# A change to a kernel

A Trainium2 kernel in raw Bass. Each change is traced through the code before it is run; then its result is given, and at the end why.

## The inputs

From the reference program:

~~~python
kernel_name = 'mk_prb_d2_jaxref_r4_50a30c'
~~~

The reference program's inputs, by name, type and shape:

~~~text
L0_attn_x: float32 [1, 4096, 256]
L0_attn_w_qkv: float32 [768, 256]
L0_attn_w_out: float32 [256, 256]
L0_attn_b_out: float32 [256]
L0_attn_proj: float32 [8, 32, 128]
L0_ffn_weight: float32 [256, 256]
L0_ffn_bias: float32 [256]
L1_attn_Wq: float32 [256, 256]
L1_attn_bq: float32 [256]
L1_attn_Wk: float32 [256, 256]
L1_attn_bk: float32 [256]
L1_attn_Wv: float32 [256, 256]
L1_attn_bv: float32 [256]
L1_attn_Wo: float32 [256, 256]
L1_attn_bo: float32 [256]
L1_attn_W1: float32 [256, 1024]
L1_attn_b1: float32 [1024]
L1_attn_W2: float32 [1024, 256]
L1_attn_b2: float32 [256]
L1_attn_g1: float32 [256]
L1_attn_beta1: float32 [256]
L1_attn_g2: float32 [256]
L1_attn_beta2: float32 [256]
L1_ffn_Wfc_s: float32 [256, 1024]
L1_ffn_bfc_s: float32 [1024]
L1_ffn_Wproj_s: float32 [1024, 256]
L1_ffn_bproj_s: float32 [256]
L1_ffn_Wr: float32 [256, 8]
L1_ffn_Wfc: float32 [8, 256, 1024]
L1_ffn_bfc: float32 [8, 1024]
L1_ffn_Wproj: float32 [8, 1024, 256]
L1_ffn_bproj: float32 [8, 256]
~~~

## The kernel

This version passes the check below. Parts that the changes do not touch are left out, as marked.

~~~python
from contextlib import ExitStack
import concourse.bass as bass
from concourse import mybir
f32 = mybir.dt.float32
bf16 = mybir.dt.bfloat16
u32 = mybir.dt.uint32
ALU = mybir.AluOpType
ACT = mybir.ActivationFunctionType
AX = mybir.AxisListType
P = 128
N_TOK = 4096
D = 256
DC = D // P
BLK = 512
NB = N_TOK // BLK
TPB = BLK // P
EPS = 1e-5
H0, HD0, F0 = 8, 32, 128
WIN = 32
# ... lines 20 to 25 left out
Q_PART = (0, 0, 1, 1, 0, 2)
# ... lines 27 to 30 left out
HID = 1024
HC = HID // P
NE = 8
NT = N_TOK // P
TOPK = 2
ET = 256
ESUB = ET // P
NTILE = (N_TOK * TOPK + NE * (ET - 1)) // ET
SLOTS = NTILE * ET
EBUF = 3
def semaphores(nc, ctx, phase, names):
    return {n: ctx.enter_context(nc.semaphore(f"{phase}_{n}")) for n in names.split()}
class Chain:
    def __init__(self, eng, sem):
        self.eng, self.sem, self.base, self.n = eng, sem, 0, 0
    def step(self, ins):
        self.n += 1
        ins.then_inc(self.sem, 1)
        self.eng.wait_ge(self.sem, self.base + self.n)
    def mark(self, ins):
        self.n += 1
        ins.then_inc(self.sem, 1)
def wait_alone(eng, sem, value, spare):
    eng.wait_ge(sem, value)
    eng.sem_inc(spare, 1)
def start_at_one(eng, *sems):
    for s in sems:
        eng.sem_inc(s, 1)
def bcast(ap, n):
    return ap.unsqueeze(len(ap.shape)).to_broadcast(list(ap.shape) + [n])
BANKS = 4
# ... lines 62 to 65 left out
def front(nc, io, scr, LG):
    with ExitStack() as ctx:
        def sb(name, shape, dt=f32):
            return ctx.enter_context(nc.sbuf_tensor("f_" + name, shape, dt))
        S = semaphores(nc, ctx, "f", "x_load x2_load tab_load wq_load pj_load wr_load w_load ident_ok consts pchain zero_ok "
                 "p_fill p_drain x_fill x_drain f_fill f_drain w_fill w_drain b_fill b_drain g_fill g_drain c_fill c_drain "
                 "wd_fill wd_drain chain0 chain1 chain2 chainf chainw rstd0_in rstd0_out rstd1_in rstd1_out rstd2_out pool1 "
                 "xn_ready xd_ready feat xb_ready den_ready xn1_ready z_ready rot_ready hi_ready r1_ready mid_ready lo_ready "
                 "wq_ready bias_ok store_t store_p store_v store_r store_x store_z spare")
        ident = sb("ident", [P, P])
        winmask = sb("winmask", [P, P])
        ones32 = sb("ones32", [P, HD0])
        mhalf = sb("mhalf", [P, TPB])
# ... lines 79 to 111 left out
        attT = sb("attT", [P, DC, BLK])
        X2 = sb("X2", [P, TPB, D])
        XN1 = sb("XN1", [P, TPB, D])
        Z = sb("Z", [P, TPB, D])
        xn1T = sb("xn1T", [P, DC, BLK])
        zT = sb("zT", [P, DC, BLK])
# ... lines 118 to 135 left out
        W = ctx.enter_context(nc.psum_tensor("f_W", [P, 2, BLK], f32))
        G = ctx.enter_context(nc.psum_tensor("f_G", [P, 2, BLK], f32))
# ... lines 138 to 146 left out
        block = ctx.enter_context(nc.Block())
        @block.sync
        def _(sp):
            def rows(t, i):
                return t[bass.ds(i * BLK, BLK), :].rearrange("(t p) c -> p t c", p=P)
# ... lines 152 to 212 left out
        def _(pool):
# ... lines 214 to 228 left out
            c.step(G_.affine_select(out=wv3, in_=wv3, compare_op=ALU.is_ge, fill=0.0,
                                    base=WIN - 1, pattern=[[WIN, P // WIN], [0, WIN]], channel_multiplier=-1))
# ... lines 231 to 260 left out
                        G_.tensor_tensor(bias0[:, 0, :], bias0[:, 0, :], bias0[:, 1, :], ALU.add).then_inc(S["bias_ok"], 1)
# ... lines 262 to 277 left out
        def _(act):
            A = nc.scalar
# ... lines 280 to 286 left out
            for it in range(ROUNDS):
# ... lines 288 to 303 left out
                if b is not None:
                    act.wait_ge(S["rstd2_out"], 2 * b + 2)
                    at_least(act, S["store_x"], b * 16)
                    for t in range(TPB):
                        A.activation(XN1[:, t, :], X2[:, t, :], ACT.Identity, bias=mr1[:, t:t + 1],
                                     scale=rstd1[:, t:t + 1]).then_inc(S["xn1_ready"], 1)
# ... lines 310 to 330 left out
                if b is not None:
# ... lines 332 to 337 left out
                    for k in range(DC):
                        act.wait_ge(S["b_fill"], b * NB_ + DC + k + 1)
                        A.activation(zT[:, k, :], G[:, k, :], ACT.Identity,
                                     bias=be1c[:, k:k + 1], scale=g1c[:, k:k + 1]).then_inc(S["b_drain"], 1)
# ... lines 342 to 346 left out
        def _(dve):
# ... lines 348 to 368 left out
                wait_alone(dve, c.sem, c.base + c.n, S["spare"])
# ... lines 370 to 427 left out
            def turn(d, m):
                dve.wait_ge(S["c_fill"], d * NC + m + 1)
                if m == 0:
                    dve.wait_ge(S["tab_load"], 16 * (d + 1))
                    at_least(dve, S["lo_ready"], d * 4)
                n, odd = m // 2, m % 2
                bank = G[:, m % 2, :]
                to = rs if odd else rc
                V.scalar_tensor_tensor(to[:, 2 * n, :], bank, bqk[:, m:m + 1], tab[:, odd, :], ALU.add, ALU.mult)
                V.scalar_tensor_tensor(to[:, 2 * n + 1, :], bank, bqk[:, m:m + 1], tab[:, 1 - odd, :],
                                       ALU.add, ALU.mult).then_inc(S["c_drain"], 1)
# ... lines 439 to 447 left out
            for it in range(ROUNDS):
# ... lines 449 to 470 left out
                if p is not None:
                    quantise(p)
                    if it == 0:
                        dve.wait_ge(S["wr_load"], 16)
                        dve.wait_ge(S["xd_ready"], 1)
                        w1 = wraw[:].rearrange("p c n -> p (c n)")
# ... lines 477 to 485 left out
        def _(pe):
            T = nc.tensor
            def transposes(bank, src, k):
                for t in range(TPB):
                    last = T.transpose(bank[:, t * P:(t + 1) * P], src[:, t, k * P:(k + 1) * P], ident[:])
                return last
# ... lines 492 to 660 left out
    def dram(name, shape, dt=f32):
# ... lines 662 to 668 left out
ROUTE_STEPS = (1, 2, 4, 8, 16)
def route(nc, io, LG, share, slot, owner):
    with ExitStack() as ctx:
        def sb(name, shape, dt=f32):
            return ctx.enter_context(nc.sbuf_tensor("r_" + name, shape, dt))
        S = semaphores(nc, ctx, "r", "tri_ok pchain both_ok counted chain num_load gate_in gate_out")
# ... lines 675 to 690 left out
        ps = ctx.enter_context(nc.psum_tensor("r_ps", [P, 2, BLK], f32))
        block = ctx.enter_context(nc.Block())
        flat = lambda t: t[:].rearrange("p t e -> p (t e)")
        @block.sync
        def _(sp):
            sp.dma_start(flat(idxkey), io["idxkey"].partition_broadcast(P)).then_inc(S["num_load"], 16)
            sp.dma_start(flat(num), io["tilenum"].partition_broadcast(P)).then_inc(S["num_load"], 16)
        @block.scalar
        def _(act):
            act.wait_ge(S["gate_in"], 1)
            nc.scalar.activation(gt[1][:], gt[0][:], ACT.Exp).then_inc(S["gate_out"], 1)
        @block.gpsimd
        def _(pool):
            nc.gpsimd.memset(tri[:], 1.0).then_inc(S["pchain"], 1)
            pool.wait_ge(S["pchain"], 1)
            nc.gpsimd.affine_select(out=tri[:], in_=tri[:], compare_op=ALU.is_gt, fill=0.0, base=0,
                                    pattern=[[1, P]], channel_multiplier=-1).then_inc(S["tri_ok"], 1)
            nc.gpsimd.memset(ones[:], 1.0).then_inc(S["tri_ok"], 1)
        @block.tensor
        def _(pe):
            pe.wait_ge(S["tri_ok"], 2)
            pe.wait_ge(S["both_ok"], 1)
            nc.tensor.matmul(ps[:, 0, 0:NT * NE], tri[:], flat(both), start=True, stop=True).then_inc(S["counted"], 1)
            nc.tensor.matmul(ps[:, 1, 0:NT * NE], ones[:], flat(both), start=True, stop=True).then_inc(S["counted"], 1)
        @block.vector
        def _(dve):
# ... lines 717 to 747 left out
            spare = run[1 - len(ROUTE_STEPS) % 2]
# ... lines 749 to 782 left out
SOFT_SCALE = float(HD1) ** -0.5
# ... lines 784 to 787 left out
def attention(nc, io, scr, slot):
    with ExitStack() as ctx:
        def sb(name, shape, dt=f32):
            return ctx.enter_context(nc.sbuf_tensor("a_" + name, shape, dt))
        def pb(name, shape, dt=f32):
            return ctx.enter_context(nc.psum_tensor("a_" + name, shape, dt))
        S = semaphores(nc, ctx, "a", "first load0 load1 ones_ok ident_ok pchain chain qk_done exp_done av_done o_copied "
                 "mp_full mp_free negmax_ready negmaxT_copied negmax_load "
                 "normed att_store row_load0 row_load1 row_store0 row_store1 spare")
        load = (S["load0"], S["load1"])
        LOADS = (NB + 1) * len(Q_PART) + 1
# ... lines 799 to 820 left out
        block = ctx.enter_context(nc.Block())
        @block.gpsimd
        def _(pool):
# ... lines 824 to 829 left out
            nc.gpsimd.affine_select(out=identf[:], in_=identf[:], compare_op=ALU.not_equal, fill=1.0,
                                    base=0, pattern=[[-1, P]], channel_multiplier=1).then_inc(S["pchain"], 1)
            pool.wait_ge(S["pchain"], 3)
            nc.gpsimd.tensor_copy(identb[:], identf[:]).then_inc(S["ident_ok"], 1)
# ... lines 834 to 848 left out
        def _(sp):
# ... lines 850 to 864 left out
            def load_group(G):
                early = S["first"] if G == 0 else load[G % 2]
# ... lines 867 to 900 left out
        def _(pe):
            T = nc.tensor
            def room(e):
                pe.wait_ge(S["mp_free"], e + 1)
# ... lines 905 to 911 left out
            def negmax_transpose(e, slot, n):
                room(e)
                wait_alone(pe, S["negmax_ready"], n + 1, S["spare"])
                T.transpose(negT_ps(slot), negparts[:].rearrange("p r c -> p (r c)"), identb[:]).then_inc(S["mp_full"], 1)
# ... lines 916 to 921 left out
            def score(n, j, b, c):
                u, h = c // HG, c % HG
                pe.wait_ge(S["exp_done"], n * CHUNKS + freed_by(c) + 1 + EXPS)
                T.matmul(ST[:, bank_of(c), :], KS[j][:, h, u * P:(u + 1) * P],
                         QS[j][:, bass.ds((b * HG + h) * BLK, BLK)], start=True, stop=True).then_inc(S["qk_done"], 1)
# ... lines 927 to 967 left out
            pe.wait_ge(S["ident_ok"], 1)
# ... lines 969 to 973 left out
            pe.wait_ge(load[0], (LOADS - FIRST) * 16)
# ... lines 975 to 977 left out
            for G in range(NG):
# ... lines 979 to 981 left out
                if not last:
                    pe.wait_ge(load[1 - j], (LOADS * ((G + 1) // 2 + 1) - (0 if G % 2 == 0 else FIRST)) * 16)
# ... lines 984 to 988 left out
        def _(act):
            act.sem_inc(S["exp_done"], EXPS)
            act.sem_inc(S["av_done"], KT)
            act.sem_inc(S["o_copied"], 1)
            def exp(n, c):
# ... lines 994 to 999 left out
                nc.scalar.activation(PT[:, c % RING, :], ST[:, bank_of(c), :], ACT.Exp,
                                     scale=SOFT_SCALE).then_inc(S["exp_done"], 1)
            def one_block(n, more):
# ... lines 1003 to 1009 left out
                nc.scalar.copy(OS[:], OT[:]).then_inc(S["o_copied"], 1)
# ... lines 1011 to 1016 left out
        def _(dve):
# ... lines 1018 to 1020 left out
            dve.sem_inc(S["mp_free"], 2)
            def maximum(e, slot, x):
                dve.wait_ge(S["mp_full"], e + 1)
                V.reduce_max(MX[:, x:x + 1], MP[:, slot, :, :].rearrange("p a n -> p (a n)"), AX.X).then_inc(S["mp_free"], 1)
# ... lines 1025 to 1030 left out
            def spread(n, e, slot, after):
# ... lines 1032 to 1034 left out
                V.tensor_copy(negT[:], negT_ps(slot)).then_inc(S["negmaxT_copied"], 1)
                dve.wait_ge(S["negmaxT_copied"], n + 1)
                dve.sem_inc(S["mp_free"], 1)
            def normalise(n, e, slot):
                dve.wait_ge(S["mp_full"], e + 1)
                o4 = MP[:, slot, 0, :].rearrange("p (t h e) -> p t h e", t=TPB, h=HG)
                c.step(V.reciprocal(rd[:], o4[:, :, :, HD1]))
                dve.wait_ge(S["att_store"], n * 16 + 1)
                V.tensor_tensor(AO[:].rearrange("p t (h e) -> p t h e", h=HG), o4[:, :, :, 0:HD1],
                                bcast(rd[:], HD1), ALU.mult).then_inc(S["normed"], 1)
                dve.wait_ge(S["normed"], n + 1 + 1)
                dve.sem_inc(S["mp_free"], 1)
            def one_block(n, more1, more2):
                c.base, c.n, k = FIRST + n * STEPS, 0, 0
# ... lines 1049 to 1058 left out
                            k += 1
                        if x == 2 * TURN_OUT:
                            normalise(n, first + k, (HEAD_EVENTS + k) % 2)
                            k += 1
                        if x == 2 * TURN_MAX and more1:
                            spread(n + 1, first + k, (HEAD_EVENTS + k) % 2, True)
                            k += 1
            for x in range(PAIRS):
                maximum(x, x % 2, x)
            shifts(0, PAIRS - 1)
            spread(0, PAIRS, PAIRS % 2, False)
            for x in range(LEAD):
                maximum(PAIRS + 1 + x, (PAIRS + 1 + x) % 2, x)
            assert c.n == FIRST
            with dve.Fori(0, NG * NB - 2) as n:
                one_block(n, True, True)
                assert c.n == STEPS
            n = NG * NB - 2
            one_block(n, True, False)
            one_block(n + 1, False, False)
# ... lines 1079 to 1267 stand in the diff
        S = semaphores(nc, ctx, "e", "load0 load1 load2 ident_ok pchain turned rows_ready up_done hid_ready "
                 "down_done y_ready store0 store1 store2 spare")
        load = (S["load0"], S["load1"], S["load2"])
        store = (S["store0"], S["store1"], S["store2"])
        ident = sb("ident", [P, P])
        WF = [sb(f"WF{j}", [P, DC, HID]) for j in range(EBUF)]
        WP = [sb(f"WP{j}", [P, HC, D]) for j in range(EBUF)]
        BF = [sb(f"BF{j}", [P, HC]) for j in range(EBUF)]
        BP = [sb(f"BP{j}", [P, D]) for j in range(EBUF)]
        XS = [sb(f"XS{j}", [P, ESUB, D]) for j in range(EBUF)]
        xT = [sb(f"xT{j}", [P, DC, ET]) for j in range(EBUF)]
        hT = [sb(f"hT{j}", [P, HC, ET]) for j in range(EBUF)]
        Y = [sb(f"Y{j}", [P, ESUB, D]) for j in range(EBUF)]
        UPB = 4
        UP = ctx.enter_context(nc.psum_tensor("e_up", [P, UPB, BLK], f32))
        DN = ctx.enter_context(nc.psum_tensor("e_dn", [P, ESUB, BLK], f32))
        TP = ctx.enter_context(nc.psum_tensor("e_tp", [P, BLK], f32))
        LOADS = 5
        ROUNDS = NTILE // EBUF
        assert ROUNDS * EBUF == NTILE
        block = ctx.enter_context(nc.Block())
        @block.gpsimd
        def _(pool):
            nc.gpsimd.memset(ident[:], 0.0).then_inc(S["pchain"], 1)
# ... lines 1292 to 1297 stand in the diff
            def fetch(j, n):
                e = sp.value_load(owner[0:1, bass.ds(n, 1)], min_val=0, max_val=NE - 1)
                one = bass.ds(e, 1)
                sp.dma_start(XS[j][:], scr["xs"][bass.ds(n * ET, ET), :].rearrange(
                    "(t p) c -> p t c", p=P)).then_inc(load[j], 16)
                sp.dma_start(WF[j][:], io["Wfc"][one, :, :].rearrange("o (c p) n -> p (o c) n", p=P)).then_inc(load[j], 16)
                sp.dma_start(BF[j][:], io["bfc"][:, one, :].rearrange("p o c -> p (o c)")).then_inc(load[j], 16)
                sp.dma_start(WP[j][:], io["Wproj"][one, :, :].rearrange("o (c p) n -> p (o c) n", p=P)).then_inc(load[j], 16)
                sp.dma_start(BP[j][:], io["bproj"][one, :].rearrange("o n -> (o n)").partition_broadcast(P)).then_inc(load[j], 16)
            def put(j, n):
                sp.dma_start(scr["ys"][bass.ds(n * ET, ET), :].rearrange("(t p) c -> p t c", p=P),
                             Y[j][:]).then_inc(store[j], 16)
            for j in range(EBUF):
                fetch(j, j)
            with sp.Fori(0, ROUNDS - 1) as g:
                for j in range(EBUF):
                    n = g * EBUF + j
                    sp.wait_ge(S["y_ready"], (n + 1) * ESUB + 1)
                    put(j, n)
                    fetch(j, n + EBUF)
            for j in range(EBUF):
                n = (ROUNDS - 1) * EBUF + j
                sp.wait_ge(S["y_ready"], (n + 1) * ESUB + 1)
                put(j, n)
            for j in range(EBUF):
                sp.wait_ge(store[j], ROUNDS * 16 + 1)
        @block.tensor
        def _(pe):
            T = nc.tensor
            def turn(j, n):
                pe.wait_ge(S["rows_ready"], n + 1)
                for t in range(ESUB):
                    for k in range(DC):
                        last = T.transpose(TP[:, k * ET + t * P:k * ET + (t + 1) * P], XS[j][:, t, k * P:(k + 1) * P], ident[:])
                last.then_inc(S["turned"], 1)
            def up(j, n, m):
                u = n * HC + m
                pe.wait_ge(S["hid_ready"], u + 1)
                for k in range(DC):
                    last = T.matmul(UP[:, m % UPB, 0:ET], WF[j][:, k, m * P:(m + 1) * P], xT[j][:, k, :],
                                    start=k == 0, stop=k == DC - 1)
                last.then_inc(S["up_done"], 1)
            def down(j, n, m):
                pe.wait_ge(S["hid_ready"], n * HC + m + 1 + UPB)
                for t in range(ESUB):
                    if m == 0:
                        pe.wait_ge(S["y_ready"], n * ESUB + 1)
                    last = T.matmul(DN[:, t, 0:D], hT[j][:, m, t * P:(t + 1) * P], WP[j][:, m, :],
                                    start=m == 0, stop=m == HC - 1)
                    if m == HC - 1:
                        last.then_inc(S["down_done"], 1)
# ... lines 1349 to 1359 left out
            pe.wait_ge(S["ident_ok"], 1)
            pe.wait_ge(load[0], LOADS * 16)
            turn(0, 0)
            pe.wait_ge(S["rows_ready"], 2)
            up(0, 0, 0)
            with pe.Fori(0, ROUNDS - 1) as g:
                for j in range(EBUF):
                    nxt = (j + 1) % EBUF
                    tile(j, g * EBUF + j, (load[nxt], (g + 1 + (j + 1) // EBUF) * LOADS * 16, nxt))
            for j in range(EBUF):
                n = (ROUNDS - 1) * EBUF + j
                tile(j, n, (load[j + 1], ROUNDS * LOADS * 16, j + 1) if j + 1 < EBUF else None)
        @block.scalar
        def _(act):
            act.sem_inc(S["hid_ready"], UPB)
            with act.Fori(0, ROUNDS) as g:
                for j in range(EBUF):
                    act.wait_ge(load[j], (g + 1) * LOADS * 16)
                    for m in range(HC):
                        act.wait_ge(S["up_done"], (g * EBUF + j) * HC + m + 1)
                        nc.scalar.activation(hT[j][:, m, :], UP[:, m % UPB, 0:ET], ACT.Gelu_apprx_tanh,
                                             bias=BF[j][:, m:m + 1]).then_inc(S["hid_ready"], 1)
        @block.vector
        def _(dve):
            V = nc.vector
            dve.sem_inc(S["rows_ready"], 1)
            def spread(j, n):
                dve.wait_ge(S["turned"], n + 1)
                V.tensor_copy(xT[j][:].rearrange("p c n -> p (c n)"), TP[:]).then_inc(S["rows_ready"], 1)
            def finish(j, n, g):
                for t in range(ESUB):
                    dve.wait_ge(S["down_done"], n * ESUB + t + 1)
                    if t == 0:
                        dve.wait_ge(store[j], g * 16 + 1)
                    V.tensor_tensor(Y[j][:, t, :], DN[:, t, 0:D], BP[j][:], ALU.add).then_inc(S["y_ready"], 1)
            spread(0, 0)
            with dve.Fori(0, ROUNDS - 1) as g:
                for j in range(EBUF):
                    spread((j + 1) % EBUF, g * EBUF + j + 1)
                    finish(j, g * EBUF + j, g)
            for j in range(EBUF):
                n = (ROUNDS - 1) * EBUF + j
# ... lines 1402 to 1489 stand in the diff
        share = ctx.enter_context(nc.sbuf_tensor("g_share", [P, TOPK, NT], f32))
        slot = ctx.enter_context(nc.sbuf_tensor("g_slot", [P, TOPK, NT], u32))
        owner = ctx.enter_context(nc.sbuf_tensor("g_owner", [P, NTILE], u32))
        with nc.sbuf_tensor("g_logits", [P, NT, NE], f32) as LG:
# ... lines 1494 to 1501 stand in the diff
    from concourse.bass_utils import run_bass_kernel_spmd
    nc = bacc.Bacc("TRN2", target_bir_lowering=False, num_devices=1)
    arrays = layouts({name: np.asarray(a) for name, a in inputs.items()})
    io = {name: nc.dram_tensor(name, a.shape, mybir.dt.from_np(a.dtype), kind="ExternalInput").ap()
          for name, a in arrays.items()}
    io["out"] = nc.dram_tensor("out", (N_TOK, D), f32, kind="ExternalOutput").ap()
    program(nc, io)
    result = run_bass_kernel_spmd(nc, [arrays], core_ids=[0])
    return result.results[0]["out"].reshape(1, N_TOK, D)
~~~

## The check

Each version is built for the chip and then run in the instruction-level simulator with its race detector on. The run must end, and the outputs must be finite and agree with the reference within bounds. A version can fail by a data race, a semaphore race, a deadlock, NaN or inf, wrong values, a read of memory that it has not written, or a refusal by the build. The simulator fills memory that was never written with NaN and refuses most reads of bytes that still belong to an earlier tile.

## Change 1, to the kernel above

~~~diff
--- before.py
+++ after.py
@@ -1079,189 +1079,7 @@
             e = HEAD_EVENTS + (n + 1) * EVENTS - LEAD + 1
             c.base, c.n = FIRST + (n + 1) * STEPS + 1, 0
             normalise(n + 2, e, e % 2)
-FF_A_USES = 12
-FF_D_USES = 4
-FF_CHAIN = 12
-def tail(nc, io, scr, slot, share):
-    with ExitStack() as ctx:
-        acc = ctx.enter_context(nc.sbuf_tensor("t_acc", [P, NB * TPB, D], f32))
-        xT = ctx.enter_context(nc.sbuf_tensor("t_xT", [P, DC, N_TOK], f32))
-        YG = ctx.enter_context(nc.sbuf_tensor("t_YG", [P, NT, TOPK, D], f32))
-        xT_load = ctx.enter_context(nc.semaphore("t_xT_load"))
-        y_load = ctx.enter_context(nc.semaphore("t_y_load"))
-        feed_forward(nc, io, scr, acc, xT, YG, slot, xT_load, y_load)
-        shared_expert(nc, io, acc, xT, YG, share, xT_load, y_load)
-def feed_forward(nc, io, scr, acc, xT, YG, slot, xT_load, y_load):
-    with ExitStack() as ctx:
-        def sb(name, shape, dt=f32):
-            return ctx.enter_context(nc.sbuf_tensor("p_" + name, shape, dt))
-        S = semaphores(nc, ctx, "p", "w_load in_load pchain chain ident_ok a_filled a_drained d_filled d_drained "
-                 "rstd_in rstd_out z_ready acc_done spare")
-        wo = sb("wo", [P, DC, D])
-        w1 = sb("w1", [P, DC, HID])
-        w2 = sb("w2", [P, HC, D])
-        b1c = sb("b1c", [P, HC])
-        g2c = sb("g2c", [P, DC])
-        be2c = sb("be2c", [P, DC])
-        bob = sb("bob", [P, D])
-        b2b = sb("b2b", [P, D])
-        ident = sb("ident", [P, P])
-        mhalf = sb("mhalf", [P, TPB])
-        ATT = sb("ATT", [P, TPB, D])
-        XN1 = sb("XN1", [P, TPB, D])
-        RES = sb("RES", [P, TPB, D])
-        Y = sb("Y", [P, TPB, D])
-        attT = sb("attT", [P, DC, BLK])
-        zT = sb("zT", [P, DC, BLK])
-        hT = sb("hT", [P, HC, BLK])
-        st = sb("st", [P, TPB, 6])
-        mv = sb("mv", [P, TPB, 2])
-        ve = sb("ve", [P, TPB])
-        rstd = sb("rstd", [P, TPB])
-        ps = ctx.enter_context(nc.psum_tensor("p_ps", [P, 2 * BANKS, BLK], f32))
-        def abank(u):
-            return ps[:, u % BANKS, :]
-        def dbank(u):
-            return ps[:, BANKS + u % BANKS, :]
-        A_ATT, A_Z, A_H = 0, DC, 2 * DC
-        D_WO, D_W2 = 0, 2
-        weights = (
-            (wo[:], io["Wo"].rearrange("(c p) n -> p c n", p=P)),
-            (w1[:], io["W1"].rearrange("(c p) n -> p c n", p=P)),
-            (w2[:], io["W2"].rearrange("(c p) n -> p c n", p=P)),
-            (b1c[:], io["b1c"]), (g2c[:], io["g2c"]), (be2c[:], io["be2c"]),
-            (bob[:], io["bo"].partition_broadcast(P)), (b2b[:], io["b2"].partition_broadcast(P)),
-        )
-        block = ctx.enter_context(nc.Block())
-        @block.sync
-        def _(sp):
-            start_at_one(sp, S["acc_done"])
-            def rows(t, i):
-                return t[bass.ds(i * BLK, BLK), :].rearrange("(t p) c -> p t c", p=P)
-            for dst, src in weights:
-                sp.dma_start(dst, src).then_inc(S["w_load"], 16)
-            with sp.Fori(0, NB) as i:
-                sp.wait_ge(S["acc_done"], i * TPB + 1)
-                sp.dma_start(ATT[:], rows(scr["att"], i)).then_inc(S["in_load"], 16)
-                sp.dma_start(XN1[:], rows(scr["xn1"], i)).then_inc(S["in_load"], 16)
-                sp.dma_start(RES[:], rows(scr["resid"], i)).then_inc(S["in_load"], 16)
-            sp.dma_start(xT[:], scr["xn1T"].rearrange("(c p) n -> p c n", p=P)).then_inc(xT_load, 16)
-        @block.gpsimd
-        def _(pool):
-            nc.gpsimd.memset(ident[:], 0.0).then_inc(S["pchain"], 1)
-            pool.wait_ge(S["pchain"], 1)
-            nc.gpsimd.affine_select(out=ident[:], in_=ident[:], compare_op=ALU.not_equal, fill=1.0,
-                                    base=0, pattern=[[-1, P]], channel_multiplier=1).then_inc(S["ident_ok"], 1)
-            nc.gpsimd.memset(mhalf[:], -0.5).then_inc(S["pchain"], 1)
-            pool.wait_ge(S["pchain"], 2)
-            with pool.Fori(0, NB) as i:
-                pool.wait_ge(S["rstd_in"], i + 1)
-                nc.gpsimd.tensor_tensor(rstd[:], ve[:], mhalf[:], ALU.pow).then_inc(S["rstd_out"], 1)
-            for t in range(NT):
-                for k in range(TOPK):
-                    nc.gpsimd.indirect_dma_start(
-                        out=YG[:, t, k, :], out_offset=None, in_=scr["ys"],
-                        in_offset=bass.IndirectOffsetOnAxis(ap=slot[:, k, t:t + 1], axis=0)).then_inc(y_load, 16)
-        @block.scalar
-        def _(act):
-            act.sem_inc(S["a_drained"], BANKS)
-            act.wait_ge(S["w_load"], 16 * len(weights))
-            with act.Fori(0, NB) as i:
-                fil = i * FF_A_USES
-                for k in range(DC):
-                    act.wait_ge(S["a_filled"], fil + A_ATT + k + 1)
-                    nc.scalar.copy(attT[:, k, :], abank(A_ATT + k)).then_inc(S["a_drained"], 1)
-                for k in range(DC):
-                    act.wait_ge(S["a_filled"], fil + A_Z + k + 1)
-                    nc.scalar.activation(zT[:, k, :], abank(A_Z + k), ACT.Identity,
-                                         bias=be2c[:, k:k + 1], scale=g2c[:, k:k + 1]).then_inc(S["a_drained"], 1)
-                for m in range(HC):
-                    act.wait_ge(S["a_filled"], fil + A_H + m + 1)
-                    nc.scalar.activation(hT[:, m, :], abank(A_H + m), ACT.Relu,
-                                         bias=b1c[:, m:m + 1]).then_inc(S["a_drained"], 1)
-        @block.vector
-        def _(dve):
-            V = nc.vector
-            c = Chain(dve, S["chain"])
-            dve.sem_inc(S["d_drained"], BANKS)
-            dve.wait_ge(S["w_load"], 16 * len(weights))
-            with dve.Fori(0, NB) as i:
-                c.base, c.n = i * FF_CHAIN, 0
-                dve.wait_ge(S["in_load"], (i + 1) * 48)
-                b2 = lambda b: b[:].unsqueeze(1).to_broadcast([P, 2, D])
-                for u in range(2):
-                    dve.wait_ge(S["d_filled"], i * FF_D_USES + D_WO + u + 1)
-                    V.tensor_tensor(Y[:, 2 * u:2 * u + 2, :], dbank(D_WO + u).rearrange("p (t n) -> p t n", t=2),
-                                    b2(bob), ALU.add).then_inc(S["d_drained"], 1)
-                    dve.wait_ge(S["d_drained"], i * FF_D_USES + BANKS + D_WO + u + 1)
-                    c.step(V.tensor_tensor(Y[:, 2 * u:2 * u + 2, :], Y[:, 2 * u:2 * u + 2, :],
-                                           XN1[:, 2 * u:2 * u + 2, :], ALU.add))
-                    c.step(V.tensor_tensor(RES[:, 2 * u:2 * u + 2, :], RES[:, 2 * u:2 * u + 2, :],
-                                           Y[:, 2 * u:2 * u + 2, :], ALU.add))
-                for t in range(TPB):
-                    c.mark(V.bn_stats(st[:, t, :], Y[:, t, :]))
-                wait_alone(dve, S["chain"], c.base + c.n, S["spare"])
-                for t in range(TPB):
-                    c.mark(V.bn_aggr(mv[:, t, :], st[:, t, :]))
-                dve.wait_ge(S["chain"], c.base + c.n)
-                V.tensor_scalar(ve[:], mv[:, :, 1], EPS, None, ALU.add).then_inc(S["rstd_in"], 1)
-                dve.wait_ge(S["rstd_out"], i + 1)
-                for t in range(TPB):
-                    V.tensor_scalar(Y[:, t, :], Y[:, t, :], mv[:, t, 0:1], rstd[:, t:t + 1],
-                                    ALU.subtract, ALU.mult).then_inc(S["z_ready"], 1)
-                for u in range(2):
-                    dve.wait_ge(S["d_filled"], i * FF_D_USES + D_W2 + u + 1)
-                    dst = acc[:, bass.ds(i * TPB + 2 * u, 2), :]
-                    V.tensor_tensor(dst, dbank(D_W2 + u).rearrange("p (t n) -> p t n", t=2),
-                                    RES[:, 2 * u:2 * u + 2, :], ALU.add).then_inc(S["d_drained"], 1)
-                    dve.wait_ge(S["d_drained"], i * FF_D_USES + BANKS + D_W2 + u + 1)
-                    V.tensor_tensor(dst, dst, b2(b2b), ALU.add).then_inc(S["acc_done"], 2)
-                assert c.n == FF_CHAIN, c.n
-        @block.tensor
-        def _(pe):
-            T = nc.tensor
-            pe.wait_ge(S["ident_ok"], 1)
-            pe.wait_ge(S["w_load"], 16 * len(weights))
-            with pe.Fori(0, NB) as i:
-                abase, dbase = i * FF_A_USES, i * FF_D_USES
-                def transposes(src, use, k):
-                    pe.wait_ge(S["a_drained"], abase + use + k + 1)
-                    for t in range(TPB):
-                        last = T.transpose(abank(use + k)[:, t * P:(t + 1) * P], src[:, t, k * P:(k + 1) * P], ident[:])
-                    last.then_inc(S["a_filled"], 1)
-                pe.wait_ge(S["in_load"], (i + 1) * 48)
-                for k in range(DC):
-                    transposes(ATT, A_ATT, k)
-                pe.wait_ge(S["a_drained"], abase + BANKS + A_ATT + DC)
-                for t in range(TPB):
-                    if t % 2 == 0:
-                        pe.wait_ge(S["d_drained"], dbase + D_WO + t // 2 + 1)
-                    for k in range(DC):
-                        last = T.matmul(dbank(D_WO + t // 2)[:, t % 2 * D:(t % 2 + 1) * D], attT[:, k, t * P:(t + 1) * P],
-                                        wo[:, k, :], start=k == 0, stop=k == DC - 1)
-                    if t % 2:
-                        last.then_inc(S["d_filled"], 1)
-                pe.wait_ge(S["z_ready"], (i + 1) * TPB)
-                for k in range(DC):
-                    transposes(Y, A_Z, k)
-                for m in range(HC):
-                    pe.wait_ge(S["a_drained"], abase + A_H + m + 1)
-                    if m == 0:
-                        pe.wait_ge(S["a_drained"], abase + BANKS + A_Z + DC)
-                    for k in range(DC):
-                        last = T.matmul(abank(A_H + m), w1[:, k, m * P:(m + 1) * P], zT[:, k, :],
-                                        start=k == 0, stop=k == DC - 1)
-                    last.then_inc(S["a_filled"], 1)
-                pe.wait_ge(S["a_drained"], abase + BANKS + A_H + HC)
-                for t in range(TPB):
-                    if t % 2 == 0:
-                        pe.wait_ge(S["d_drained"], dbase + D_W2 + t // 2 + 1)
-                    for k in range(HC):
-                        last = T.matmul(dbank(D_W2 + t // 2)[:, t % 2 * D:(t % 2 + 1) * D], hT[:, k, t * P:(t + 1) * P],
-                                        w2[:, k, :], start=k == 0, stop=k == HC - 1)
-                    if t % 2:
-                        last.then_inc(S["d_filled"], 1)
-def routed_experts(nc, io, scr, owner):
+def routed_experts(nc, io, scr, owner, tt):
     with ExitStack() as ctx:
         def sb(name, shape, dt=f32):
             return ctx.enter_context(nc.sbuf_tensor("e_" + name, shape, dt))
@@ -1292,6 +1110,10 @@
             pool.wait_ge(S["pchain"], 1)
             nc.gpsimd.affine_select(out=ident[:], in_=ident[:], compare_op=ALU.not_equal, fill=1.0,
                                     base=0, pattern=[[-1, P]], channel_multiplier=1).then_inc(S["ident_ok"], 1)
+            pool.wait_ge(S["up_done"], EBUF * HC)
+            tail_weights(pool, io, tt)
+            for i in range(2):
+                tail_rows(pool, scr, tt, i)
         @block.sync
         def _(sp):
             start_at_one(sp, S["y_ready"], *store)
@@ -1402,88 +1224,255 @@
                 if j + 1 < EBUF:
                     spread(j + 1, n + 1)
                 finish(j, n, ROUNDS - 1)
-def shared_expert(nc, io, acc, xT, YG, share, xT_load, y_load):
+TAIL_IN = 4
+TAIL_W = 12
+UPS = 2 * HC
+TURN_Z, TURN_ATT = 6, 13
+TAIL_USES = UPS + 2 * DC
+def tail_tiles(nc, ctx):
+    def sb(name, shape, dt=f32):
+        return ctx.enter_context(nc.sbuf_tensor("t_" + name, shape, dt))
+    tt = semaphores(nc, ctx, "t", "w_load early0 early1 load0 load1")
+    tt["wo"] = sb("wo", [P, DC, D])
+    tt["w1"] = sb("w1", [P, DC, HID])
+    tt["w2"] = sb("w2", [P, HC, D])
+    tt["wfs"] = sb("wfs", [P, DC, HID])
+    tt["wps"] = sb("wps", [P, HC, D])
+    tt["b1c"] = sb("b1c", [P, HC])
+    tt["bfs"] = sb("bfs", [P, HC])
+    tt["g2c"] = sb("g2c", [P, DC])
+    tt["be2c"] = sb("be2c", [P, DC])
+    tt["bob"] = sb("bob", [P, D])
+    tt["b2b"] = sb("b2b", [P, D])
+    tt["bpb"] = sb("bpb", [P, D])
+    for name in ("ATT", "XN1", "RES"):
+        tt[name] = [sb(f"{name}{j}", [P, TPB, D]) for j in range(2)]
+    tt["xT"] = [sb(f"xT{j}", [P, DC, BLK]) for j in range(2)]
+    return tt
+def tail_weights(eng, io, tt):
+    rows = lambda w: w.rearrange("(c p) n -> p c n", p=P)
+    for dst, src in ((tt["wo"], rows(io["Wo"])), (tt["wfs"], rows(io["Wfc_s"])), (tt["wps"], rows(io["Wproj_s"])),
+                     (tt["w1"], rows(io["W1"])), (tt["w2"], rows(io["W2"])),
+                     (tt["b1c"], io["b1c"]), (tt["bfs"], io["bfc_s"]), (tt["g2c"], io["g2c"]), (tt["be2c"], io["be2c"]),
+                     (tt["bob"], io["bo"].partition_broadcast(P)), (tt["b2b"], io["b2"].partition_broadcast(P)),
+                     (tt["bpb"], io["bproj_s"].partition_broadcast(P))):
+        eng.dma_start(dst[:], src).then_inc(tt["w_load"], 16)
+def rows_load(tt, i):
+    return (tt[f"early{i}"], TAIL_IN * 16) if i < 2 else (tt[f"load{i % 2}"], i // 2 * TAIL_IN * 16)
+def tail_rows(eng, scr, tt, i):
+    j, n = i % 2, slice(i * BLK, (i + 1) * BLK)
+    there = rows_load(tt, i)[0]
+    for name, src in (("ATT", "att"), ("XN1", "xn1"), ("RES", "resid")):
+        eng.dma_start(tt[name][j][:], scr[src][n, :].rearrange("(t p) c -> p t c", p=P)).then_inc(there, 16)
+    eng.dma_start(tt["xT"][j][:], scr["xn1T"][:, n].rearrange("(c p) n -> p c n", p=P)).then_inc(there, 16)
+def tail(nc, io, scr, slot, share, tt):
     with ExitStack() as ctx:
         def sb(name, shape, dt=f32):
-            return ctx.enter_context(nc.sbuf_tensor("m_" + name, shape, dt))
-        S = semaphores(nc, ctx, "m", "load up_done hid_ready down_done down_read mixed acc_done out_store")
-        WF = sb("WF", [P, DC, HID])
-        WP = sb("WP", [P, HC, D])
-        BF = sb("BF", [P, HC])
-        BP = sb("BP", [P, D])
-        hT = sb("hT", [P, HC, BLK])
-        tmp = sb("tmp", [P, 2, D])
-        UP = ctx.enter_context(nc.psum_tensor("m_up", [P, BANKS, BLK], f32))
-        DN = ctx.enter_context(nc.psum_tensor("m_dn", [P, BANKS, BLK], f32))
-        LOADS = 4
+            return ctx.enter_context(nc.sbuf_tensor("u_" + name, shape, dt))
+        S = semaphores(nc, ctx, "u", "pchain ident_ok chain bias_ok a_filled a_drained w_filled w_drained d_filled d_drained "
+                 "rstd_in rstd_out z_ready mixed y_load0 y_load1 out_store")
+        y_load = (S["y_load0"], S["y_load1"])
+        ATT, XN1, RES, xT = tt["ATT"], tt["XN1"], tt["RES"], tt["xT"]
+        up_w, down_w = (tt["wfs"], tt["w1"]), (tt["wps"], tt["w2"])
+        ident = sb("ident", [P, P])
+        mhalf = sb("mhalf", [P, TPB])
+        bout = sb("bout", [P, D])
+        YG = [sb(f"YG{j}", [P, TPB, TOPK, D]) for j in range(2)]
+        OUT = [sb(f"OUT{j}", [P, TPB, D]) for j in range(2)]
+        Y = sb("Y", [P, TPB, D])
+        Z = sb("Z", [P, TPB, D])
+        attT = sb("attT", [P, DC, BLK])
+        zT = sb("zT", [P, DC, BLK])
+        HR = 4
+        hT = sb("hT", [P, HR, BLK])
+        st = sb("st", [P, TPB, 6])
+        mv = sb("mv", [P, TPB, 2])
+        ve = sb("ve", [P, TPB])
+        rstd = sb("rstd", [P, TPB])
+        A = ctx.enter_context(nc.psum_tensor("u_a", [P, BANKS, BLK], f32))
+        W = ctx.enter_context(nc.psum_tensor("u_w", [P, 2, BLK], f32))
+        DN = ctx.enter_context(nc.psum_tensor("u_d", [P, 2, BLK], f32))
+        pairs = lambda bank: bank.rearrange("p (t n) -> p t n", t=2)
+        def use_up(i, u):
+            return DC + i * TAIL_USES + u + (DC if u >= TURN_Z else 0) + (DC if u >= TURN_ATT and i < NB - 1 else 0)
+        def use_z(i, k):
+            return DC + i * TAIL_USES + TURN_Z + k
+        def use_att(i, k):
+            return k if i == 0 else DC + (i - 1) * TAIL_USES + DC + TURN_ATT + k
         block = ctx.enter_context(nc.Block())
         @block.sync
         def _(sp):
-            sp.dma_start(WF[:], io["Wfc_s"].rearrange("(c p) n -> p c n", p=P)).then_inc(S["load"], 16)
-            sp.dma_start(BF[:], io["bfc_s"]).then_inc(S["load"], 16)
-            sp.dma_start(WP[:], io["Wproj_s"].rearrange("(c p) n -> p c n", p=P)).then_inc(S["load"], 16)
-            sp.dma_start(BP[:], io["bproj_s"].partition_broadcast(P)).then_inc(S["load"], 16)
-            with sp.Fori(0, NB) as b:
-                sp.wait_ge(S["acc_done"], (b + 1) * TPB)
-                sp.dma_start(io["out"][bass.ds(b * BLK, BLK), :].rearrange("(t p) c -> p t c", p=P),
-                             acc[:, bass.ds(b * TPB, TPB), :]).then_inc(S["out_store"], 16)
+            def put(i):
+                sp.wait_ge(S["d_drained"], 2 * (i + 1))
+                sp.dma_start(io["out"][i * BLK:(i + 1) * BLK, :].rearrange("(t p) c -> p t c", p=P),
+                             OUT[i % 2][:]).then_inc(S["out_store"], 16)
+            for i in range(2, NB):
+                put(i - 2)
+                tail_rows(sp, scr, tt, i)
+            put(NB - 2)
+            put(NB - 1)
             sp.wait_ge(S["out_store"], NB * 16)
+        @block.gpsimd
+        def _(pool):
+            nc.gpsimd.memset(ident[:], 0.0).then_inc(S["pchain"], 1)
+            pool.wait_ge(S["pchain"], 1)
+            nc.gpsimd.affine_select(out=ident[:], in_=ident[:], compare_op=ALU.not_equal, fill=1.0,
+                                    base=0, pattern=[[-1, P]], channel_multiplier=1).then_inc(S["ident_ok"], 1)
+            nc.gpsimd.memset(mhalf[:], -0.5).then_inc(S["pchain"], 1)
+            pool.wait_ge(S["pchain"], 2)
+            for i in range(NB):
+                if i >= 2:
+                    pool.wait_ge(S["mixed"], (i - 1) * TPB)
+                for t in range(TPB):
+                    for k in range(TOPK):
+                        n = i * TPB + t
+                        nc.gpsimd.indirect_dma_start(
+                            out=YG[i % 2][:, t, k, :], out_offset=None, in_=scr["ys"],
+                            in_offset=bass.IndirectOffsetOnAxis(ap=slot[:, k, n:n + 1], axis=0)).then_inc(y_load[i % 2], 16)
+                pool.wait_ge(S["rstd_in"], i + 1)
+                nc.gpsimd.tensor_tensor(rstd[:], ve[:], mhalf[:], ALU.pow).then_inc(S["rstd_out"], 1)
         @block.tensor
         def _(pe):
             T = nc.tensor
-            pe.wait_ge(xT_load, 16)
-            pe.wait_ge(S["load"], 16 * LOADS)
-            with pe.Fori(0, NB) as b:
-                def up(m):
-                    if m < BANKS:
-                        pe.wait_ge(S["hid_ready"], b * HC + 1)
-                    else:
-                        pe.wait_ge(S["hid_ready"], b * HC + m - BANKS + 1 + 1)
+            def room(use):
+                if use >= BANKS:
+                    pe.wait_ge(S["a_drained"], use - BANKS + 1)
+            def turn(src, k, use):
+                room(use)
+                for t in range(TPB):
+                    last = T.transpose(A[:, use % BANKS, t * P:(t + 1) * P], src[:, t, k * P:(k + 1) * P], ident[:])
+                last.then_inc(S["a_filled"], 1)
+            def turn_att(i):
+                pe.wait_ge(*rows_load(tt, i))
+                for k in range(DC):
+                    turn(ATT[i % 2], k, use_att(i, k))
+            def turn_z(i):
+                pe.wait_ge(S["z_ready"], (i + 1) * TPB)
+                for k in range(DC):
+                    turn(Z, k, use_z(i, k))
+            def project(i):
+                pe.wait_ge(S["a_drained"], use_att(i, DC - 1) + 1)
+                for t in range(TPB):
+                    if i and t % 2 == 0:
+                        pe.wait_ge(S["w_drained"], 2 * (i - 1) + t // 2 + 1)
                     for k in range(DC):
-                        last = T.matmul(UP[:, m % BANKS, :], WF[:, k, m * P:(m + 1) * P],
-                                        xT[:, k, bass.ds(b * BLK, BLK)], start=k == 0, stop=k == DC - 1)
-                    last.then_inc(S["up_done"], 1)
-                def down(m):
-                    pe.wait_ge(S["hid_ready"], b * HC + m + 1 + 1)
-                    for t in range(TPB):
-                        if m == 0:
-                            pe.wait_ge(S["down_read"], b * TPB + 1)
-                        last = T.matmul(DN[:, t, 0:D], hT[:, m, t * P:(t + 1) * P], WP[:, m, :],
-                                        start=m == 0, stop=m == HC - 1)
-                        if m == HC - 1:
-                            last.then_inc(S["down_done"], 1)
-                up(0)
-                for m in range(1, HC):
-                    up(m)
-                    down(m - 1)
-                down(HC - 1)
+                        last = T.matmul(W[:, t // 2, t % 2 * D:(t % 2 + 1) * D], attT[:, k, t * P:(t + 1) * P],
+                                        tt["wo"][:, k, :], start=k == 0, stop=k == DC - 1)
+                    if t % 2:
+                        last.then_inc(S["w_filled"], 1)
+            def up(i, u):
+                m, half, use = u % HC, u // HC, use_up(i, u)
+                room(use)
+                if u == HC:
+                    pe.wait_ge(S["a_drained"], use_z(i, DC - 1) + 1)
+                src = zT if half else xT[i % 2]
+                for k in range(DC):
+                    last = T.matmul(A[:, use % BANKS, :], up_w[half][:, k, m * P:(m + 1) * P], src[:, k, :],
+                                    start=k == 0, stop=k == DC - 1)
+                last.then_inc(S["a_filled"], 1)
+            def down(i, u):
+                m, half = u % HC, u // HC
+                pe.wait_ge(S["a_drained"], use_up(i, u) + 1)
+                for t in range(TPB):
+                    if u == 0 and i and t % 2 == 0:
+                        pe.wait_ge(S["d_drained"], 2 * (i - 1) + t // 2 + 1)
+                    last = T.matmul(DN[:, t // 2, t % 2 * D:(t % 2 + 1) * D], hT[:, u % HR, t * P:(t + 1) * P],
+                                    down_w[half][:, m, :], start=u == 0 and t % 2 == 0, stop=u == UPS - 1 and t % 2 == 1)
+                    if u == UPS - 1 and t % 2:
+                        last.then_inc(S["d_filled"], 1)
+            pe.wait_ge(S["ident_ok"], 1)
+            turn_att(0)
+            pe.wait_ge(tt["w_load"], TAIL_W * 16)
+            for i in range(NB):
+                project(i)
+                for u in range(UPS):
+                    if u == TURN_Z:
+                        turn_z(i)
+                    if u == TURN_ATT and i + 1 < NB:
+                        turn_att(i + 1)
+                    up(i, u)
+                    if u:
+                        down(i, u - 1)
+                    elif i:
+                        down(i - 1, UPS - 1)
+            down(NB - 1, UPS - 1)
         @block.scalar
         def _(act):
-            act.sem_inc(S["hid_ready"], 1)
-            act.wait_ge(S["load"], 16 * LOADS)
-            with act.Fori(0, NB) as b:
-                for m in range(HC):
-                    act.wait_ge(S["up_done"], b * HC + m + 1)
-                    nc.scalar.activation(hT[:, m, :], UP[:, m % BANKS, :], ACT.Gelu_apprx_tanh,
-                                         bias=BF[:, m:m + 1]).then_inc(S["hid_ready"], 1)
+            def copy_att(i):
+                for k in range(DC):
+                    use = use_att(i, k)
+                    act.wait_ge(S["a_filled"], use + 1)
+                    nc.scalar.copy(attT[:, k, :], A[:, use % BANKS, :]).then_inc(S["a_drained"], 1)
+            def copy_z(i):
+                for k in range(DC):
+                    use = use_z(i, k)
+                    act.wait_ge(S["a_filled"], use + 1)
+                    nc.scalar.activation(zT[:, k, :], A[:, use % BANKS, :], ACT.Identity, bias=tt["be2c"][:, k:k + 1],
+                                         scale=tt["g2c"][:, k:k + 1]).then_inc(S["a_drained"], 1)
+            copy_att(0)
+            act.wait_ge(tt["w_load"], TAIL_W * 16)
+            for i in range(NB):
+                for u in range(UPS):
+                    if u == TURN_Z:
+                        copy_z(i)
+                    if u == TURN_ATT and i + 1 < NB:
+                        copy_att(i + 1)
+                    m, use = u % HC, use_up(i, u)
+                    act.wait_ge(S["a_filled"], use + 1)
+                    nc.scalar.activation(hT[:, u % HR, :], A[:, use % BANKS, :], ACT.Relu if u >= HC else ACT.Gelu_apprx_tanh,
+                                         bias=(tt["b1c"] if u >= HC else tt["bfs"])[:, m:m + 1]).then_inc(S["a_drained"], 1)
         @block.vector
         def _(dve):
             V = nc.vector
-            dve.sem_inc(S["down_read"], 1)
-            dve.wait_ge(S["load"], 16 * LOADS)
-            dve.wait_ge(y_load, NT * TOPK * 16)
-            with dve.Fori(0, NB) as b:
+            c = Chain(dve, S["chain"])
+            over = lambda b, n: b[:].unsqueeze(1).to_broadcast([P, n, D])
+            def drain(i):
+                j = i % 2
+                if i >= 2:
+                    dve.wait_ge(S["out_store"], (i - 1) * 16)
+                for u in range(2):
+                    dve.wait_ge(S["d_filled"], 2 * i + u + 1)
+                    V.tensor_tensor(OUT[j][:, 2 * u:2 * u + 2, :], pairs(DN[:, u, :]), RES[j][:, 2 * u:2 * u + 2, :],
+                                    ALU.add).then_inc(S["d_drained"], 1)
+            dve.wait_ge(tt["w_load"], TAIL_W * 16)
+            c.step(V.tensor_tensor(bout[:], tt["b2b"][:], tt["bpb"][:], ALU.add))
+            for i in range(NB):
+                j = i % 2
+                dve.wait_ge(*rows_load(tt, i))
+                c.step(V.tensor_tensor(XN1[j][:], XN1[j][:], over(tt["bob"], TPB), ALU.add))
+                for u in range(2):
+                    dve.wait_ge(S["w_filled"], 2 * i + u + 1)
+                    V.tensor_tensor(Y[:, 2 * u:2 * u + 2, :], pairs(W[:, u, :]), XN1[j][:, 2 * u:2 * u + 2, :],
+                                    ALU.add).then_inc(S["w_drained"], 1)
+                if i:
+                    drain(i - 1)
+                dve.wait_ge(S["w_drained"], 2 * (i + 1))
                 for t in range(TPB):
-                    n = b * TPB + t
-                    a = acc[:, bass.ds(n, 1), :].rearrange("p o c -> p (o c)")
-                    for k in range(TOPK):
-                        y = YG[:, bass.ds(n, 1), k, :].rearrange("p o c -> p (o c)")
-                        V.scalar_tensor_tensor(a, y, share[:, k, bass.ds(n, 1)], a, ALU.mult, ALU.add).then_inc(S["mixed"], 1)
-                        dve.wait_ge(S["mixed"], n * TOPK + k + 1)
-                    dve.wait_ge(S["down_done"], n + 1)
-                    V.tensor_tensor(tmp[:, t % 2, :], DN[:, t, 0:D], BP[:], ALU.add).then_inc(S["down_read"], 1)
-                    dve.wait_ge(S["down_read"], n + 1 + 1)
-                    V.tensor_tensor(a, tmp[:, t % 2, :], a, ALU.add).then_inc(S["acc_done"], 1)
+                    c.mark(V.bn_stats(st[:, t, :], Y[:, t, :]))
+                dve.wait_ge(S["chain"], c.n)
+                for t in range(TPB):
+                    c.mark(V.bn_aggr(mv[:, t, :], st[:, t, :]))
+                dve.wait_ge(S["chain"], c.n)
+                V.tensor_scalar(ve[:], mv[:, :, 1], EPS, None, ALU.add).then_inc(S["rstd_in"], 1)
+                dve.wait_ge(S["rstd_out"], i + 1)
+                for t in range(TPB):
+                    V.tensor_scalar(Z[:, t, :], Y[:, t, :], mv[:, t, 0:1], rstd[:, t:t + 1],
+                                    ALU.subtract, ALU.mult).then_inc(S["z_ready"], 1)
+                c.step(V.tensor_tensor(RES[j][:], RES[j][:], Y[:], ALU.add))
+                c.step(V.tensor_tensor(RES[j][:], RES[j][:], over(bout, TPB), ALU.add))
+                dve.wait_ge(y_load[j], (i // 2 + 1) * TPB * TOPK * 16)
+                for k in range(TOPK):
+                    for t in range(TPB):
+                        ins = V.scalar_tensor_tensor(RES[j][:, t, :], YG[j][:, t, k, :], share[:, k, i * TPB + t:i * TPB + t + 1],
+                                                     RES[j][:, t, :], ALU.mult, ALU.add)
+                        if k == 0:
+                            c.mark(ins)
+                        else:
+                            ins.then_inc(S["mixed"], 1)
+                    if k == 0:
+                        dve.wait_ge(S["chain"], c.n)
+                dve.wait_ge(S["mixed"], (i + 1) * TPB)
+            drain(NB - 1)
 def program(nc, io):
     scr = scratch(nc)
     with ExitStack() as ctx:
@@ -1494,8 +1483,10 @@
             front(nc, io, scr, LG)
             route(nc, io, LG, share, slot, owner)
         attention(nc, io, scr, slot)
-        routed_experts(nc, io, scr, owner)
-        tail(nc, io, scr, slot, share)
+        with ExitStack() as late:
+            tt = tail_tiles(nc, late)
+            routed_experts(nc, io, scr, owner, tt)
+            tail(nc, io, scr, slot, share, tt)
 def kernel(**inputs):
     import numpy as np
     import concourse.bacc as bacc
~~~

### Trace

1. Hunks in order.
 - `feed_forward` and the old `tail` go; `routed_experts` gains `tt`.
 - The expert pool block gains a wait on `up_done`, then `tail_weights` and `tail_rows` for blocks 0 and 1 (semaphores `w_load`, `early0`, `early1`).
 - `shared_expert` goes. New are `tail_tiles`, the load helpers and a merged `tail`: tiles `YG`, `OUT`, `Y`, `Z`, `attT`, `zT`, ring `hT`; PSUM `A` (4 banks), `W` (2), `DN` (2); semaphores such as `a_filled`, `d_drained`, `mixed`, `out_store`.
 - `program` opens `late` around the experts and the tail.

2. Space. `tt` per partition: `wo` 2 KiB, four large weights 32, three row biases 3, six row tiles 24, two `xT` 8, about 69 KiB. Experts: WF 24, WP 24, BP 3, XS 6, xT 6, hT 24, Y 6, ident 0.5, about 94. The tail's own tiles: YG 16, OUT 8, Y, Z, attT, zT 16, hT 8, small ones, about 50. The larger pair is about 163 KiB beside small `g_` tiles, well under 208. PSUM is 4+2+2 = 8 banks. It fits.

3. Pool prefetch. `pool.wait_ge(S["up_done"], EBUF * HC)` asks for 24; PE raises `up_done` 8 per tile over 39 tiles, so it ends. The weights add 12·16 = 192 to `w_load`, matching `TAIL_W * 16`. Each early semaphore gets 4·16 = 64, matching `TAIL_IN * 16`. The tiles live in `late`, so they outlast the experts block. The final waits on the stores of `att`, `xn1`, `resid` lie in omitted lines.

4. Numbering of uses in `A`. Block 0: att 0,1; up 0..5 at 2..7; z at 8,9; up 6..12 at 10..16; att of block 1 at 17,18 (`DC + 0 + DC + 13 + k`); up 13..15 at 19..21. Block 1 up 0 is 22. Block 7: base 142, up 15 at 142+15+2 = 159, no att. ACT walks the same order, so `a_drained` counts uses, and `room` asks for `use - 3`, the drain of that bank's previous use. Closed.

5. Is a slot of `hT` overwritten while still read? The ring has 4 slots. ACT writes slot `u % 4` after `a_filled` of up(u), which PE issues after down(u-2). The Trainium skill's TensorE page says matmuls complete in program order, so down(u-4) has finished. Between blocks, up(i,0) follows down(i-1,14), and 16 is a multiple of 4. `attT` is rewritten after up(i,12), well past project(i); `zT` is rewritten after up(i,15). These close.

6. Accumulation in `DN`: `start=u == 0 and t % 2 == 0`. Token tiles 0 and 1 share bank 0. At u=0, t=0 clears the bank's bits and writes columns 0..255; t=1 has no start, finds its bits clear on columns 256..511 and overwrites. Later u add to both halves. The skill's PSUM page names exactly this idiom for disjoint columns. In `project`, the t=1 start comes after t=0 is complete, and only bits are cleared. The values hold.

7. Could PE and DVE meet in a bank? `down(i,0)` waits `d_drained` ≥ 2(i-1)+t//2+1 before entering each bank, so bank 0 is reused while only bank 1 may still drain. `project` does likewise with `w_drained`. Progress: `drain(i-1)` needs down(i-1,15), which PE issues after up(i,0) and before `turn_z(i)`, so `z_ready(i)` can follow. No cycle.

8. DVE hazards. `Y` of block i+1 is written after `w_filled`, raised by project(i+1), which PE runs after `turn_z(i)` has waited `z_ready`; thus the Z instructions have finished reading `Y`, `mv`, `rstd`. `Z` itself is free by the same route. `RES` updates are chained, and `mixed` is awaited before `drain`. Each DVE instruction has at most one PSUM input.

9. Input buffers. `put(i-2)` waits `d_drained` ≥ 2(i-1), then `tail_rows(i)` reloads parity i%2. For i=2 that is 2: drain(0) is finished, and all readers of ATT0, XN1, RES0, xT0 precede it. `load0` awaits 64 at i=2 and 128 at i=4; the loads for 4 are issued after block 2 is drained, so no foreign increments reach the first wait.

10. Gathers. `YG[0]` for i=2 is issued after `mixed` ≥ 4, which is block 0's k=1 pass; k=0 was awaited through `chain`. `y_load0` goes 128, 256, 384, 512, each batch following the previous wait. Pool never waits on work that needs its own later gathers.

11. Output buffers. `OUT` has two copies, but there is one `out_store`. Sync runs put(0) at `d_drained` 2, tail_rows(2), put(1) at `d_drained` 4, and so on. DVE's `drain(i)` for i≥2 waits `out_store` ≥ (i-1)·16 before writing `OUT[i % 2]`. Question: at that wait, can only put(0..i-2) have added? For i=2: DVE finishes drain(1) in iteration 2, making `d_drained` 4, so sync may issue put(1). drain(2) comes later, in iteration 3, and waits for 16, meant as put(0).

12. Does anything make put(1) start after put(0) lands? Sync has no wait on `out_store` before the end. put(1) waits only `d_drained` 4; drain(1) has no `out_store` wait since i<2. Completed loads for block 2 say nothing of put(0)'s writes. So put(0) and put(1) can be in flight together, both adding to `out_store`; some of put(1)'s 16 can make up the 16. The Trainium skill's DMA page describes this very case: two DMAs in flight on one semaphore can satisfy a wait early, and completion is not FIFO per issuing engine.

13. A middle trip: drain(5) waits 64 for puts 0..3; put(4) is issued after drain(4), which waited 48 (puts 0..2). put(3) and put(4) can overlap again. The final `NB * 16` is exact. Consequence: DVE could overwrite `OUT[0]` while put(0) still reads it.

14. Weighing. Counts, space, PSUM and ordering elsewhere close. The remaining fault is the wait on `out_store`, which increments of two unordered DMAs can meet; a detector should meet it first at drain(2). The overwrite of `OUT` is the follow-on and needs an unlucky schedule. Forecast: a semaphore race.

Verdict before the run: it fails with a semaphore race (chance of passing: 15 in 100).

### Result

The version passed the check. It also gave the right result on a Trainium2 chip.

## Why change 1 passed

A near version deadlocked:

~~~text
DeadlockException: Deadlock detected!
simulate(): machine quiescent with 45 timeline(s) still parked — deadlock:
  core 0 I-17929: parked on SemWait { wait: SyncWait { sync_type: semaphore, id: 219, ant_name: Some("u_d_drained"), wait_mode: sem_ge_imm, wait_value: Some(16), wait_reg: None }, receive_overhead_ns: 0 }
  core 0 I-19445: parked on SemWait { wait: SyncWait { sync_type: semaphore, id: 215, ant_name: Some("u_a_drained"), wait_mode: sem_ge_imm, wait_value: Some(160), wait_reg: None }, receive_overhead_ns: 29 }
[cut]
~~~

From that version to this one:

~~~diff
--- before.py
+++ after.py
@@ -1295,5 +1295,5 @@
         pairs = lambda bank: bank.rearrange("p (t n) -> p t n", t=2)
         def use_up(i, u):
-            return DC + i * TAIL_USES + u + (DC if u >= TURN_Z else 0) + (DC if u >= TURN_ATT else 0)
+            return DC + i * TAIL_USES + u + (DC if u >= TURN_Z else 0) + (DC if u >= TURN_ATT and i < NB - 1 else 0)
         def use_z(i, k):
             return DC + i * TAIL_USES + TURN_Z + k
~~~

The easiest place to break is the shared numbering of the four banks of `A`. PE and ACT both count uses with `use_up`, `use_z` and `use_att`, so the numbers must run without a gap. The last block has no following `turn_att`, and `i < NB - 1` removes its `DC`. Block 7 starts at 2 + 7·20 = 142, so up 12 is use 156 and up 13 to 15 are uses 157, 158 and 159: 160 uses in all.

Without that condition up 13 becomes 159, though only 157 uses came before it. ACT waits for `a_filled` 160. PE fills up 13 and up 14, reaching 159, then in `down(i, 13)` waits for `a_drained` 160. The message prints that wait, and a `u_d_drained` wait of 16, which is the last `put`. ACT's own wait is not among the printed lines.

The stores are safe too. `put(1)` needs `drain(1)`, which follows `dve.wait_ge(*rows_load(tt, i))` for block 2. Sync issues those loads after `put(0)`. The Trainium skill's DMA page says an engine's semaphore increment lands only after every earlier write from that engine. With 128 partitions outermost, all 16 engines take part, so full loads mean that `put(0)` has landed. The check and the chip run agree.

The trace in hindsight. Step 12 went wrong: "Completed loads for block 2 say nothing of put(0)'s writes." It took the DMA page's warning about two transfers sharing a semaphore and left out the same page's strongly ordered increment. Sync runs `put(i - 2)` and then `tail_rows(sp, scr, tt, i)`, and DVE waits for those rows before `drain(i - 1)`, which releases `put(i - 1)`. So `put(0)` has landed before `put(1)` is issued.

Step 13 repeats the error: `put(4)` needs `drain(4)`, which follows the wait for block 5's rows, issued after `put(3)`. Only `put(6)` and `put(7)` may overlap, and the one wait then open is the exact `NB * 16`. The overwrite of `OUT` in step 13 falls with it, and so does the ranking in step 14. Step 4 counted the uses of `A` correctly, 159 as the last, but did not name the `i < NB - 1` condition as what keeps the numbers gapless.

To carry over. When several stores share a semaphore, check whether a wait on loads issued later on the same queue, using all 16 engines, already shows that the earlier store has landed. Where two engines compute use numbers by formula, run the last block, in which a term drops out.
